# A change to a kernel

A Trainium2 kernel in Tile. Each change is traced through the code before it is run; then its result is given, and at the end why.

## The kernel

This version passes the check below. Parts that the changes do not touch are left out, as marked.

~~~python
from contextlib import ExitStack
import concourse.bass as bass
import concourse.tile as tile
from concourse import mybir
from concourse.bass import ds
from concourse._compat import with_exitstack
from concourse.masks import make_identity
F32 = mybir.dt.float32
BF16 = mybir.dt.bfloat16
F16 = mybir.dt.float16
I32 = mybir.dt.int32
AF = mybir.ActivationFunctionType
OP = mybir.AluOpType
AX = mybir.AxisListType
ENG = mybir.EngineType
P = 128
EPS = 1e-5
class _Kernel:
    def __init__(self, ctx, tc, a, out):
        self.ctx, self.tc, self.nc, self.a, self.out = ctx, tc, tc.nc, a, out
        self.N, self.D = a["x"].shape
        self.E = a["src"].shape[0]
        self.NT = -(-self.N // P)
        self.NP = self.NT * P
# ... lines 25 to 30 left out
        most = self.SC * P + self.NT * (self.CH - 1)
        self.NK = -(-most // (P * self.CH)) * self.CH
        pad = self.NS * (self.CH - 1)
        self.tiles = []
# ... lines 35 to 43 left out
        self.half = self.N // 2
        self.main = ctx.enter_context(tc.tile_pool(name="main", bufs=1))
        self.work = ctx.enter_context(tc.tile_pool(name="work", bufs=2))
        self.psum = ctx.enter_context(
            tc.tile_pool(name="psum", bufs=1, space=bass.MemoryType.PSUM)
        )
        self.dram = ctx.enter_context(
            tc.tile_pool(name="dram", bufs=1, space=bass.MemoryType.DRAM)
# ... lines 52 to 54 left out
    def ps_b(self, name):
        return self.psum.tile([P, 512], F32, tag="B", name=name, bufs=4)
# ... lines 57 to 59 left out
    def load_values(self, row, engine, most):
        loads, values = self.nc.values_load_multi_w_load_instructions(
            row, engines=[engine], min_val=0, max_val=most,
            skip_runtime_bounds_check_because="the row is clamped", bass_reorder=False,
        )
        for ins in loads:
            self.tc.keep_in_program_order(ins)
        return values
    def constants(self):
# ... lines 69 to 73 left out
        self.before = c.tile([P, P], F32, name="before")
        nc.gpsimd.affine_select(
            out=self.before, in_=self.ones, compare_op=OP.is_ge, fill=0.0, base=-1,
            pattern=[[1, P]], channel_multiplier=-1,
# ... lines 78 to 82 left out
        nc.gpsimd.iota(iota_i, pattern=[[1, 512]], base=0, channel_multiplier=0)
        self.iota = c.tile([P, 512], F32, name="iota")
        nc.vector.tensor_copy(self.iota, iota_i)
        part_i = self.work.tile([P, 1], I32, name="part_i", bufs=1)
        nc.gpsimd.iota(part_i, pattern=[[1, 1]], base=0, channel_multiplier=1)
        self.pcols = c.tile([P, 3], F32, name="pcols")
        for i, v in enumerate((1.0, 0.0, float(P))):
# ... lines 90 to 92 left out
        nc.gpsimd.affine_select(
            out=self.norow, in_=self.ones[:, 0:1], compare_op=OP.is_ge, fill=0.0,
            base=-(self.N - (self.NT - 1) * P), pattern=[[1, 1]], channel_multiplier=1,
        )
    def load_x(self):
        nc, NT = self.nc, self.NT
# ... lines 99 to 107 left out
    def layer_norm(self, name):
        xn = self.normed(name)
        self.norm_tiles(xn, 0, self.NT)
        return xn
    def normed(self, name):
        return self.main.tile([P, self.NT, self.D], F32, tag="xn", name=name)
    def norm_tiles(self, xn, t0, t1):
        nc = self.nc
        mv = self.work.tile([P, self.NT, 2], F32, name="ln_mv", bufs=2)
        for t in range(t0, t1):
            st = self.work.tile([P, 6], F32, name="ln_st", bufs=4)
            nc.vector.bn_stats(st, self.x[:, t, :])
            nc.vector.bn_aggr(mv[:, t, :], st)
        rs = self.work.tile([P, self.NT], F32, name="ln_rs", bufs=2)
        nc.scalar.activation(rs[:, t0:t1], mv[:, t0:t1, 1], AF.Sqrt, bias=self.eps)
        nc.vector.reciprocal(rs[:, t0:t1], rs[:, t0:t1])
        for t in range(t0, t1):
            nc.vector.tensor_scalar(
                xn[:, t, :], self.x[:, t, :], mv[:, t, 0:1], rs[:, t : t + 1],
                op0=OP.subtract, op1=OP.mult,
            )
    def transposed(self, src, n, name, evac=None):
        nc, c = self.nc, n // P
        pt = self.ps_b(f"ps_{name}")
        for i in range(c):
            nc.tensor.transpose(pt[:, i * P : (i + 1) * P], src[:, i * P : (i + 1) * P], self.ident)
        dst = self.work.tile([P, c, P], F32, tag=f"T{c}", name=name, bufs=3)
        (evac or nc.scalar.copy)(dst.rearrange("p c q -> p (c q)"), pt[:, :n])
        return dst
    def ranked(self, pool, key, nb, cols, tiles, name):
        nc = self.nc
        cum = pool.tile([P, nb, cols], F32, name=f"{name}_cum")
        cnt = pool.tile([P, nb], F32, name=f"{name}_cnt")
        for b in range(nb):
            nc.vector.tensor_tensor_scan(
                cum[:, b, :], self.ones_row[:, :cols], key(b), 0.0, op0=OP.mult, op1=OP.add
            )
        nc.vector.tensor_copy(cnt, cum[:, :, cols - 1])
        ps = self.ps_b(f"{name}_ps")
        nc.tensor.matmul(ps[:, :nb], self.before, cnt, start=True, stop=True)
        ps2 = self.ps_b(f"{name}_ps2")
        nc.tensor.matmul(ps2[:, :nb], self.ones, cnt, start=True, stop=True)
        n_i = pool.tile([P, nb], I32, name=f"{name}_ni")
        nc.vector.tensor_scalar(n_i, ps2[:, :nb], float(P - 1), None, op0=OP.add)
        nc.vector.tensor_scalar(n_i, n_i, 7, None, op0=OP.logical_shift_right)
        n_f = pool.tile([P, nb], F32, name=f"{name}_nf")
        nc.vector.tensor_copy(n_f, n_i)
        end = pool.tile([P, nb], F32, name=f"{name}_end")
        nc.vector.tensor_tensor_scan(
            end, self.ones_row[:, :nb], n_f, 0.0, op0=OP.mult, op1=OP.add
        )
        base = pool.tile([P, nb], F32, name=f"{name}_base")
        nc.vector.tensor_sub(base, end, n_f)
        nc.vector.tensor_scalar(base, base, float(P), -1.0, op0=OP.mult, op1=OP.add)
        nc.vector.tensor_add(base, base, ps[:, :nb])
        for b in range(nb):
            nc.scalar.activation(
                cum[:, b, :], cum[:, b, :], AF.Identity, bias=base[:, b : b + 1]
            )
        bk = pool.tile([1, tiles], F32, name=f"{name}_bk")
        nc.vector.memset(bk, 0.0)
        for b in range(nb - 1):
# ... lines 170 to 176 stand in the diff
        engine.memset(dst, pad)
        done = 0
        for n in (96, rows - 96):
            nc.sync.dma_start(
                dst[done : done + n, :],
                src[done * EC : (done + n) * EC].rearrange("(p t) -> p t", t=EC),
            )
            done += n
        if rest:
            nc.sync.dma_start(
                dst[rows : rows + 1, :rest], src[rows * EC : self.E].rearrange("(p t) -> p t", p=1)
            )
    def sort_constants(self, c):
        nc, EC, NT = self.nc, self.EC, self.NT
        NS, C, NK = self.NS, self.SC, self.NK
        def row(name, pattern, n, dt, base=0, mult=0):
            i = rows.tile([P, n], I32, tag="row_i", name=f"{name}_i", bufs=1)
            nc.gpsimd.iota(i, pattern=pattern, base=base, channel_multiplier=mult)
# ... lines 195 to 197 left out
        J, KC = self.SJ, NK // self.CH
        with self.tc.tile_pool(name="rows", bufs=1) as rows:
            num_p = row("num_p", [[1, P], [0, J]], P * J, F16)
            num_k = row("num_k", [[1, NK], [0, J]], NK * J, F16)
            self.chunk_no = row("chunk_no", [[0, NS], [P, KC], [1, 1]], NS * KC, F32, mult=1)
            self.tile_no = row("tile_no", [[P, 4], [1, 1]], 4, F32, mult=1)
            self.start_no = row("start_no", [[self.tiles[0] * P // self.CH, NT]], NT, F32)
        self.room = c.tile([P, NT], F32, name="room")
        nc.vector.memset(self.room, float(self.tiles[0] * P // self.CH))
        nc.vector.memset(self.room[:, NT - 1 :], float(self.tiles[-1] * P // self.CH))
        self.num_p = num_p.rearrange("p (r j) -> p r j", j=J)
        self.num_k = num_k.rearrange("p (r j) -> p r j", j=J)
        def starts(name, n, step):
            t = c.tile([P, n], F32, name=name)
            nc.gpsimd.memset(t, 1.0)
            nc.gpsimd.memset(t.rearrange("p (a b) -> p a b", b=step)[:, :, 0:1], 0.0)
# ... lines 214 to 221 left out
        self.ident_h = self.main.tile([P, P], F16, name="ident_h")
        nc.vector.tensor_copy(self.ident_h, self.ident)
    def edge_table(self, name, V):
        nc, CH, n = self.nc, self.CH, self.MT + self.OT
        trash = self.NS * P * (self.NK // CH)
        tab = self.dram.tile([n * P // CH + trash, CH * V], F16, name=f"{name}_tab")
        with self.tc.tile_pool(name=f"{name}_init", bufs=1) as pool:
            z = pool.tile([P, P * V], F16, name=f"{name}_z")
            nc.gpsimd.memset(z, 0.0)
            rows = tab[: n * P // CH, :].rearrange("(k a) c -> k (a c)", a=P // CH)
            for k in range(0, n, P):
                m = min(P, n - k)
                nc.sync.dma_start(rows[k : k + m, :], z[:m, :])
        return tab
    def zero_sums(self, name, W):
        nc = self.nc
        sums = self.dram.tile([self.NT, P, W], F32, name=name)
        with self.tc.tile_pool(name=f"{name}_init", bufs=1) as pool:
# ... lines 240 to 245 left out
    def sort_edges(self, pool, rp, name, seg, other, value, bits, tab, help, roomy):
        nc, tc, EC, NT, MT, OT = self.nc, self.tc, self.EC, self.NT, self.MT, self.OT
        NS, C, NK, CH, J = self.NS, self.SC, self.NK, self.CH, self.SJ
        KC, PT = NK // CH, P // CH
        assert CH == 8 and PT == 16
        V = tab.shape[1] // CH
        st = {}
        def tl(shape, dt, nm, at=rp, **kw):
            return at.tile(shape, dt, name=f"{name}_{nm}", **kw)
        def tmp(dt, nm="tmp"):
            return rp.tile([P, EC], dt, tag="row", name=f"{name}_{nm}", bufs=16 if roomy else 7)
        def load_in():
            seg_i = tmp(I32, "seg")
            self.load_edges(seg_i, seg, self.NP, help)
            oth_i = tmp(I32, "oth")
            self.load_edges(oth_i, other, 0, help)
            val = tmp(F32 if bits else I32, "val")
# ... lines 263 to 286 left out
        def places():
# ... lines 288 to 291 left out
            for b0 in range(0, NT, piece):
# ... lines 293 to 299 left out
                hv = hot.rearrange("p b (s t) -> p b s t", t=C)
# ... lines 301 to 313 left out
            ni = small("ni", dt=I32)
# ... lines 315 to 324 left out
            ti = small("ti", NT, I32)
# ... lines 326 to 334 left out
            base = small("base")
# ... lines 336 to 343 left out
            for b in range(NT):
# ... lines 345 to 348 left out
                cum = tmp(F32, "cum")
# ... lines 350 to 393 left out
            at = tl([P, NS, KC], F32, "at")
# ... lines 395 to 422 left out
            bk = tl([P, 4], F32, "bk")
# ... lines 424 to 429 left out
            pi = tmp(I32)
# ... lines 431 to 443 left out
        sent = []
        def move(s, mp):
            pp, kp, dig, to = st["pp"], st["kp"], st["dig"], st["to"]
            ps = self.ps_b(f"{name}_mv")
            for j0 in range(0, C, J):
                t0 = s * C + j0
                hp = tl([P, P, J], F16, "hp", mp, bufs=3)
# ... lines 451 to 454 left out
                hk = tl([P, NK, J], F16, "hk", mp, bufs=2)
# ... lines 456 to 482 left out
        def load():
            nb, m = self.KB, MT // self.KB
            st["idx"] = self.main.tile([P, MT], I32, tag="idx", name=f"{name}_idx")
            st["row"] = self.main.tile([P, MT], F32, tag="row", name=f"{name}_row")
            st["val"] = self.main.tile([P, MT], F32, tag="val", name=f"{name}_val")
            wide = [self.dram.tile([MT, P], BF16, name=f"{name}_w{i}") for i in range(1 + (not bits))]
            with tc.tile_pool(name=f"{name}_back", bufs=1) as bp:
                tk = bp.tile([P, nb, P, V], F16, name=f"{name}_tk")
                rows = tab[: MT * PT, :].rearrange("(k a) (e v) -> k (a e) v", a=PT, v=V)
                for i in range(nb):
                    ld = nc.sync.dma_start(tk[:m, i], rows[i * m : (i + 1) * m])
                    for s in sent:
                        tc.add_manual_dep(
                            ld.ins, s.ins.name,
                            mybir.DependencyInfo(
                                mybir.DependencyClass.Sync, mybir.DependencyReason.DATA
                            ),
                            reason="sorted records",
                        )
                def turned(v):
                    pt = self.psum.tile([P, 1024], F16, tag="B", name=f"{name}_pt", bufs=4)
                    for i in range(nb):
                        nc.tensor.transpose(
                            pt[:, i * P : i * P + m], tk[:m, i, :, v], self.ident_h[:m, :m]
                        )
                    return pt[:, : nb * P].rearrange("p (i k) -> p i k", k=P)[:, :, :m]
                def kept(t):
                    return t.rearrange("p (i k) -> p i k", k=m)
                nc.vector.tensor_scalar(
                    kept(st["idx"]), turned(0), float(self.half), None, op0=OP.add
                )
                nc.vector.tensor_scalar(kept(st["row"]), turned(1), -1.0, None, op0=OP.add)
                for i, w in enumerate(wide):
                    wb = bp.tile([P, nb, P], BF16, name=f"{name}_wb{i}")
                    nc.vector.tensor_copy(wb[:m], tk[:m, :, :, 1 + i])
                    nc.sync.dma_start(w.rearrange("(i k) p -> k i p", k=m), wb[:m])
                if bits:
                    d = [bp.tile([P, MT], I32, name=f"{name}_d{v}") for v in range(3)]
                    for v in range(3):
                        nc.vector.tensor_copy(kept(d[v]), turned(2 + v))
                    self.join_bits(st["val"].bitcast(I32), d)
                else:
                    nc.vector.tensor_copy(kept(st["val"]), turned(2))
            st["wide"] = wide
            return st
# ... lines 528 to 549 left out
    def edges_beyond(self, name, st, table, width, near, W, message, sums):
        nc, tc, V, nv = self.nc, self.tc, st["V"], near.shape[2]
        PT = P // self.CH
        more = nc.values_load(
            st["more"][0:1, 0:1], min_val=0, max_val=self.OT,
            skip_runtime_bounds_check_because="the edges are that many at most",
# ... lines 556 to 559 left out
        with tc.If(more > 0):
            with tc.tile_pool(name=f"{name}_far", bufs=1) as pool:
# ... lines 562 to 565 left out
                with tc.For_i(0, more) as k:
                    rec = tl("rec", [V], F16)
                    nc.sync.dma_start(rec, recs[ds(k, 1)].rearrange("o p v -> p (o v)"))
                    bk = pool.tile([1, 1], I32, name=f"{name}_b")
# ... lines 570 to 580 left out
                    rows = tl("rows", [width])
                    nc.gpsimd.indirect_dma_start(
                        out=rows, out_offset=None, in_=table,
                        in_offset=bass.IndirectOffsetOnAxis(ap=idx[:, 0:1], axis=0),
# ... lines 585 to 610 left out
    def edge_stages(self, pool, st, table, width, into, near, others, messages, W, sums, finish):
# ... lines 612 to 620 left out
            src = st["wide"][i][self.first[b] : self.first[b] + self.tiles[b], :]
# ... lines 622 to 626 left out
        def gather(g, b, k, n, head, last):
            if head:
                now[b] = [spread(i, b) for i in range(len(st["wide"]))]
            rows = pool.tile([P, G, into], F32, name="rows", bufs=3)
            for j in range(n):
                nc.gpsimd.indirect_dma_start(
                    out=rows[:, j, :width], out_offset=None, in_=table,
                    in_offset=bass.IndirectOffsetOnAxis(
# ... lines 635 to 684 left out
    def pipelined(self, stages, fill=()):
        groups, done = self.edge_groups(), {}
        fill = iter(fill)
        for step in range(len(groups) + len(stages) - 1):
# ... lines 689 to 696 left out
    def heads_features(self):
        nc, a, NT, D = self.nc, self.a, self.NT, self.D
        H, _, O = a["L0_gnn_Ws"].shape
        self.H, self.O = H, O
        HO, C = H * O, D // P
# ... lines 702 to 712 left out
        with self.tc.tile_pool(name="feat", bufs=2) as pool:
# ... lines 714 to 732 left out
            for t0 in range(0, NT, 5):
                f = pool.tile([P, 5, HO + 2 * H], F32, name="f0")
                n = min(5, NT - t0)
                for t in range(t0, t0 + n):
                    xt = self.transposed(xn[:, t, :], D, "x_t")
                    pf = self.ps_b("ps_f0")
# ... lines 739 to 746 left out
    def heads_edges(self, st, fill, done):
        nc, NT, H, O, G, MT = self.nc, self.NT, self.H, self.O, self.GRP, self.MT
# ... lines 749 to 755 left out
        def far(pool, rows, near, val, oh):
# ... lines 757 to 759 left out
            nc.vector.tensor_add(s, s, rows[:, HO:])
            nc.vector.tensor_scalar(s, s, -1.0 / 20.0, 0.0, op0=OP.mult, op1=OP.min)
            msg = pool.tile([P, W], F32, name="far_m0")
            nc.scalar.activation(msg[:, HO:], s, AF.Exp)
            nc.vector.tensor_tensor(
                msg[:, :HO].rearrange("p (h o) -> p h o", o=O),
                rows[:, :HO].rearrange("p (h o) -> p h o", o=O),
                msg[:, HO:, None].to_broadcast([P, H, O]), op=OP.mult,
# ... lines 768 to 770 left out
        with self.tc.tile_pool(name="edge0", bufs=2) as pool:
# ... lines 772 to 776 left out
            def messages(k, n, rows, near, oh):
                s = pool.tile([P, G, H], F32, name="s0")
                s = s[:, :n, :]
                nc.vector.tensor_add(s, near[:, :n, :], rows[:, :n, HO:])
                nc.vector.tensor_add(s, s, own[:, k : k + n, :])
                nc.vector.tensor_scalar(s, s, -1.0 / 20.0, 0.0, op0=OP.mult, op1=OP.min)
# ... lines 783 to 786 left out
                nc.vector.tensor_tensor(
                    msg[:, :n, :HO].rearrange("p j (h o) -> p j h o", o=O),
                    rows[:, :n, :HO].rearrange("p j (h o) -> p j h o", o=O),
                    w[:, :, :, None].to_broadcast([P, n, H, O]), op=OP.mult,
                )
                return oh, msg
            def finish(b, acc):
# ... lines 794 to 798 left out
                nc.vector.tensor_tensor(v, v, r[:, :, None].to_broadcast([P, H, O]), op=OP.mult)
# ... lines 800 to 803 left out
            ), fill)
    def gate(self, pool):
        nc, a, NT, D = self.nc, self.a, self.NT, self.D
        NE = a["L0_ffn_w1"].shape[0]
        C = D // P
        assert NT * NE <= 512
        self.xtab = self.dram.tile([self.NP, D], F32, name="xtab")
        xv = self.xtab.rearrange("(t p) d -> p t d", p=P)
        gw = pool.tile([P, C, NE], F32, name="gw")
        nc.sync.dma_start(gw, a["L0_ffn_gate_w"].rearrange("(c p) e -> p c e", p=P))
        self.gate_b = pool.tile([P, NE], F32, name="gb")
        self.row_bcast(self.gate_b, a["L0_ffn_gate_b"], NE)
        self.logits = pool.tile([P, NT, NE], F32, name="logits")
        xn = self.normed("xn1")
        ends = list(range(5, NT - 4, 5)) + [NT - 2, NT]
        def done(b):
# ... lines 820 to 822 left out
            t0, t1 = ends[i - 1] if i else 0, b + 1
            self.norm_tiles(xn, t0, t1)
            nc.sync.dma_start(xv[:, t0:t1, :], xn[:, t0:t1, :])
            pl = self.ps_b("ps_logit")
            for t in range(t0, t1):
                xt = self.transposed(xn[:, t, :], D, "x_t")
                for c in range(C):
                    nc.tensor.matmul(
                        pl[:, (t - t0) * NE : (t - t0 + 1) * NE], xt[:, c, :], gw[:, c, :],
                        start=(c == 0), stop=(c == C - 1),
                    )
            nc.vector.tensor_tensor(
                self.logits[:, t0:t1, :],
                pl[:, : (t1 - t0) * NE].rearrange("p (t e) -> p t e", e=NE),
                self.gate_b[:, None, :].to_broadcast([P, t1 - t0, NE]), op=OP.add,
            )
        return done
    def experts(self, fill):
        nc, tc, a, NT, D = self.nc, self.tc, self.a, self.NT, self.D
        NE, _, HID = a["L0_ffn_w1"].shape
# ... lines 843 to 851 stand in the diff
            def col(name, dt=F32):
                return pool.tile([P, NT], dt, name=name, bufs=1)
            def wide(v):
                return v[:, :, None].to_broadcast(sh)
            m = col("m")
            nc.vector.tensor_reduce(m, pr, AX.X, OP.max)
            nc.vector.tensor_sub(pr, pr, wide(m))
            nc.scalar.activation(pr, pr, AF.Exp)
            nc.vector.tensor_reduce(m, pr, AX.X, OP.add)
            nc.vector.reciprocal(m, m)
            nc.vector.tensor_mul(pr, pr, wide(m))
            ie = self.iota[:, None, :NE].to_broadcast(sh)
            hot, top = [], []
            tmp = big("tmp")
            for i in range(2):
                v, ix, oh = col(f"top{i}"), col(f"ix{i}"), big(f"hot{i}")
                nc.vector.tensor_reduce(v, pr, AX.X, OP.max)
                nc.vector.tensor_tensor(tmp, pr, wide(v), op=OP.is_lt)
                nc.vector.scalar_tensor_tensor(
                    tmp, tmp, float(NE), ie, op0=OP.mult, op1=OP.add
                )
                nc.vector.tensor_reduce(ix, tmp, AX.X, OP.min)
                nc.vector.tensor_scalar(ix, ix, float(NE - 1), None, op0=OP.min)
                nc.vector.tensor_tensor(oh, ie, wide(ix), op=OP.is_equal)
                if i == 0:
                    nc.vector.scalar_tensor_tensor(
                        pr, oh, -2.0, pr, op0=OP.mult, op1=OP.add
                    )
                hot.append(oh)
                top.append(v)
            gs = col("gs")
            nc.vector.tensor_add(gs, top[0], top[1])
            nc.vector.reciprocal(gs, gs)
            for v in top:
# ... lines 886 to 892 stand in the diff
            nc.gpsimd.iota(ni, pattern=[[1, RT], [0, J]], base=0, channel_multiplier=0)
            num_r = pool.tile([P, RT, J], F16, name="num_r", bufs=1)
# ... lines 895 to 904 stand in the diff
            for i in range(2):
                pos = col(f"pos{i}")
# ... lines 907 to 913 stand in the diff
            bits = pool.tile([P, NC], I32, name="place_c", bufs=1)
            nc.vector.tensor_scalar(bits, pi, 7, None, op0=OP.logical_shift_right)
            nc.vector.tensor_copy(hi, bits)
            pw = self.ps_b("ps_who")
            for j0 in range(0, NC, J):
                n = min(J, NC - j0)
                hp = pool.tile([P, P, J], F16, name="who_p")
                nc.vector.tensor_tensor(
                    hp[:, :, :n], self.num_p[:, :, :n],
                    lo[:, None, j0 : j0 + n].to_broadcast([P, P, n]), op=OP.is_equal,
                )
                hk = pool.tile([P, RT, J], F16, name="who_k")
                nc.vector.tensor_tensor(
# ... lines 927 to 946 stand in the diff
                for i, w in enumerate(("L0_ffn_w1", "L0_ffn_w2")):
                    nc.sync.dma_start(
                        w12[:, i],
                        a[w][ds(e, 1)].rearrange("o (c p) h -> p (o c) h", p=P),
                    )
                w3 = pool.tile([P, HC, D], F32, name="w3", bufs=4)
# ... lines 953 to 964 stand in the diff
                for i in range(2):
                    for c in range(C):
                        nc.tensor.matmul(
                            ph[:, i * HID : (i + 1) * HID], xt[:, c, :], w12[:, i, c, :],
                            start=(c == 0), stop=(c == C - 1),
                        )
                hid = pool.tile([P, HID], F32, name="hid")
                nc.scalar.activation(hid, ph[:, :HID], AF.Silu)
                nc.vector.tensor_mul(hid, hid, ph[:, HID : 2 * HID])
                live[k] = w3, hid
            def turned(k):
                w3, hid = live.pop(k)
                live[k] = w3, self.transposed(hid, HID, "h_t")
            def result(k):
                w3, ht = live.pop(k)
                py = self.ps_b("ps_y")
                for c in range(HC):
# ... lines 982 to 1015 stand in the diff
        self.R, self.W1 = R, D + 1
        W3 = a["L1_gnn_W3"].shape[0]
        self.table1 = self.dram.tile([self.NP, D + 1], F32, name="table1")
        self.near1 = self.main.tile([P, self.NB, 1], F32, name="near1")
        nc.vector.memset(self.near1, 0.0)
        RC = -(-R // P)
        self.rel_w = self.main.tile([P, RC, D + 1], F32, name="rel_w")
# ... lines 1023 to 1038 stand in the diff
                wx[:, :, :D], a["L1_gnn_weight_neighbor"].rearrange("(c p) d -> p c d", p=P)
            )
            for i in range(2):
                nc.vector.tensor_copy(wx[:, :, D + i], wv[:, i * C : (i + 1) * C])
            rt = pool.tile([P, C, R], F32, name="rt", bufs=1)
            for r0 in range(0, R, P):
                n = min(P, R - r0)
                re = pool.tile([P, D], F32, name="re")
                nc.sync.dma_start(re[:n, :], a["L1_gnn_rel_emb"][r0 : r0 + n, :])
                pt = self.ps_b("ps_rt")
# ... lines 1049 to 1053 left out
            for r0 in range(0, R, P):
                n = min(P, R - r0)
                pw = self.ps_b("ps_rw")
                for c in range(C):
                    nc.tensor.matmul(
                        pw[:n, :D], rt[:, c, r0 : r0 + n], wx[:, c, :D],
                        start=(c == 0), stop=(c == C - 1),
                    )
                nc.vector.tensor_copy(self.rel_w[:n, r0 // P, :D], pw[:n, :D])
                pc = self.ps_b("ps_rc")
                for c in range(C):
                    nc.tensor.matmul(
                        pc[:n, 0:1], rt[:, c, r0 : r0 + n], wv[:, 2 * C + c : 2 * C + c + 1],
# ... lines 1067 to 1069 left out
                nc.vector.memset(rs, 0.0)
                nc.vector.tensor_copy(rs[:n, 0:1], pc[:n, 0:1])
                self.parts(
                    [self.rel_p[:, r0 // P, q, :] for q in range(3)], rs[:, 0:1], rs[:, 1:2]
                )
            ps = self.ps_b("ps_rs")
            for c in range(C):
                nc.tensor.matmul(
                    ps[:, :R], wv[:, 2 * C + c : 2 * C + c + 1].to_broadcast([P, P]), rt[:, c, :],
# ... lines 1079 to 1100 stand in the diff
        W, R0 = D + 1 + R, D + 1
        def weight(al, s, t):
            nc.vector.scalar_tensor_tensor(s, s, 0.01, s, op0=OP.mult, op1=OP.max)
            nc.scalar.activation(al, s, AF.Exp)
            nc.vector.reciprocal(t, al)
            nc.vector.tensor_mul(al, al, t)
        def far(pool, rows, near, val, oh):
            msg = pool.tile([P, W], F32, name="far_m1")
            s = pool.tile([P, 3], F32, name="far_s1")
            nc.vector.scalar_tensor_tensor(
                msg[:, R0:], self.iota[:, :R], val, self.rel_s,
                op0=OP.is_equal, op1=OP.mult, accum_out=s[:, 0:1],
            )
            nc.vector.tensor_add(s[:, 0:1], s[:, 0:1], near)
            nc.vector.tensor_add(s[:, 0:1], s[:, 0:1], rows[:, D:])
            weight(s[:, 1:2], s[:, 0:1], s[:, 2:3])
            nc.vector.tensor_scalar(msg[:, R0:], self.iota[:, :R], val, None, op0=OP.is_equal)
            nc.vector.tensor_copy(msg[:, :R0], rows)
            nc.vector.tensor_scalar(oh, oh, s[:, 1:2], None, op0=OP.mult)
            return msg
        self.edges_beyond("s1", st, self.table1, R0, self.near1, W, far, self.sums1)
        with self.tc.tile_pool(name="edge1", bufs=2) as pool:
            near = pool.tile([P, NT, 3, 1], BF16, name="near1p", bufs=1)
            tmp = pool.tile([P, NT, 1], F32, name="near1t", bufs=1)
            self.parts([near[:, :, q, :] for q in range(3)], self.near1[:, :NT, :], tmp)
# ... lines 1126 to 1128 left out
            def messages(k, n, rows, near, oh):
                s = pool.tile([P, 3, G], F32, name="s1")
                nc.vector.tensor_add(s[:, 0, :n], near[:, :n, 0], rows[:, :n, D])
                weight(s[:, 1, :n], s[:, 0, :n], s[:, 2, :n])
                sh = [P, n, R]
                nc.vector.tensor_tensor(
                    rows[:, :n, R0:], self.numbers[:, None, :R].to_broadcast(sh),
                    st["val"][:, k : k + n, None].to_broadcast(sh), op=OP.is_equal,
# ... lines 1137 to 1142 left out
                return ow, rows
            def finish(t, acc):
                pt = self.ps_b("ps_cnt")
                rc = [(r0, min(P, R - r0)) for r0 in range(0, R, P)]
                ct = pool.tile([P, len(rc), P], F32, name="ct")
                for i, (r0, n) in enumerate(rc):
# ... lines 1149 to 1151 left out
                    nc.scalar.copy(ct[:n, i, :], pt[:n, i * P : (i + 1) * P])
                pr = self.ps_b("ps_rel")
# ... lines 1154 to 1158 left out
                ht = self.transposed(self.h1[:, t, :], D, "x_t")
                pw = self.ps_b("ps_loop")
                for c in range(C):
                    nc.tensor.matmul(
                        pw[:, : 2 * D], ht[:, c, :], lw[:, c].rearrange("p i d -> p (i d)"),
                        start=(c == 0), stop=(c == C - 1),
                    )
                xt = self.x[:, t, :]
                v = pool.tile([P, D], F32, name="agg")
                nc.vector.tensor_add(v, acc[:, :D], pr[:, :D])
                nc.vector.scalar_tensor_tensor(xt, v, 0.0, xt, op0=OP.max, op1=OP.add)
# ... lines 1170 to 1172 left out
                for i in range(2):
                    nc.vector.scalar_tensor_tensor(
                        xt, pw[:, i * D : (i + 1) * D], has[:, i : i + 1], xt,
                        op0=OP.mult, op1=OP.add,
                    )
            others = [(self.pcols[:, 1 + i : 2 + i], self.rel_p[:, i]) for i in range(-(-R // P))]
            self.pipelined(self.edge_stages(
                pool, st, self.table1, R0, W, near, others, messages, W, self.sums1, finish
            ))
    def depths(self):
        nc, a, N, NT, D = self.nc, self.a, self.N, self.NT, self.D
        HID = a["L1_ffn_w1"].shape[1]
        C, HC = D // P, HID // P
        kk = max(1, int(0.5 * N))
        kk = kk - 1 if kk > 1 else 1
        with self.tc.tile_pool(name="ffn", bufs=2) as pool:
# ... lines 1189 to 1206 left out
            for t in range(NT):
                junk = pool.tile([P, D], F32, name="junk")
                nc.vector.scalar_tensor_tensor(
                    junk, z[:, t, :], 1.0, wr, op0=OP.mult, op1=OP.mult,
                    accum_out=wc[:, t : t + 1],
# ... lines 1212 to 1214 left out
            for t in range(0, NT, 4):
                n = min(4, NT - t)
                pw = self.ps_b("ps_row")
# ... lines 1218 to 1223 left out
            after = pool.tile([P, P], F32, name="after", bufs=1)
            nc.gpsimd.affine_select(
                out=after, in_=self.ones, compare_op=OP.is_ge, fill=0.0, base=-1,
                pattern=[[-1, P]], channel_multiplier=1,
# ... lines 1228 to 1230 left out
            for t in range(NT):
                w = wc[:, t : t + 1]
                lo, hi = t * P, min(N, (t + 1) * P)
                for i, (s, e, op) in enumerate(((0, lo, OP.is_ge), (lo, N, OP.is_gt))):
                    if e > s:
                        cmp = pool.tile([P, N], mybir.dt.bfloat16, name="cmp")
                        nc.vector.tensor_scalar(
                            cmp[:, s:e], wrow[:, s:e], w, None, op0=op, op1=OP.add,
                            accum_out=rank[:, t, i : i + 1],
                        )
                eq = pool.tile([P, P], F32, name="eq")
                nc.vector.scalar_tensor_tensor(
                    eq[:, : hi - lo], wrow[:, lo:hi], w, after[:, : hi - lo],
                    op0=OP.is_equal, op1=OP.mult, accum_out=rank[:, t, 2:3],
# ... lines 1245 to 1247 left out
            nc.vector.scalar_tensor_tensor(cf, cf, float(kk), wc, op0=OP.is_lt, op1=OP.mult)
            for t0 in range(0, NT, 4):
                nt = min(4, NT - t0)
                zt = pool.tile([P, C, 512], F32, name="zt4")
                for c in range(C):
                    pz = self.ps_b("ps_z")
                    for i in range(nt):
                        nc.tensor.transpose(
                            pz[:, i * P : (i + 1) * P], z[:, t0 + i, c * P : (c + 1) * P], self.ident
                        )
                    nc.scalar.copy(zt[:, c, : nt * P], pz[:, : nt * P])
                h = pool.tile([P, HC, 512], F32, name="h4")
                for f in range(HC):
                    ph = self.ps_b("ps_hid")
# ... lines 1262 to 1269 left out
                for i in range(nt):
                    t = t0 + i
                    py = self.ps_b("ps_out")
# ... lines 1273 to 1279 left out
                    nc.vector.scalar_tensor_tensor(
                        o, o, cf[:, t : t + 1], z[:, t, :], op0=OP.mult, op1=OP.add
# ... lines 1282 to 1285 left out
    def run(self):
# ... lines 1287 to 1293 left out
        with tc.tile_pool(name="sort_c", bufs=1) as consts:
            self.sort_constants(consts)
            with tc.tile_pool(name="sort0", bufs=1) as pool:
                with tc.tile_pool(name="rank0", bufs=1) as rank:
                    ranking, steps, load = self.sort_edges(
# ... lines 1299 to 1304 left out
                with tc.tile_pool(name="move0", bufs=1) as moves:
                    for step in steps:
                        step(moves)
                self.sums0 = self.zero_sums("sums0", self.D + a["L0_gnn_Ws"].shape[0])
                self.sums1 = self.zero_sums("sums1", self.D + 1 + a["L1_gnn_rel_emb"].shape[0])
            self.heads_features()
            st = load()
            with tc.tile_pool(name="sort1", bufs=1) as pool:
                with tc.tile_pool(name="rank1", bufs=1) as rank:
                    ranking, steps, load = self.sort_edges(
                        pool, rank, "s1", a["dst"], a["src"], a["edge_type_200"], False, tab1,
                        nc.vector, False,
# ... lines 1317 to 1325 stand in the diff
    _Kernel(ctx, tc, a, out).run()
_INS = [
    "x", "src", "dst", "edge_type_200", "edge_weight",
    "L0_gnn_Ws", "L0_gnn_bs", "L0_gnn_aw", "L0_gnn_ab",
    "L0_ffn_gate_w", "L0_ffn_gate_b", "L0_ffn_w1", "L0_ffn_w2", "L0_ffn_w3",
    "L1_gnn_rel_emb", "L1_gnn_weight_neighbor", "L1_gnn_a", "L1_gnn_W3",
    "L1_gnn_loop_weight", "L1_gnn_evolve_loop_weight",
    "L1_ffn_wr", "L1_ffn_br", "L1_ffn_w1", "L1_ffn_b1", "L1_ffn_w2", "L1_ffn_b2",
]
_OUTS = [((3125, 256), "float32")]
def kernel(**inputs):
# ... lines 1337 to 1350 left out
    for i, (shape, dtype) in enumerate(_OUTS):
        dt = _mybir.dt.from_np(_np.dtype(dtype))
        outs.append(nc.dram_tensor(f"out_{i}_dram", shape, dt, kind="ExternalOutput").ap())
# ... lines 1354 to 1356 left out
    got = tuple(r.results[0][f"out_{i}_dram"] for i in range(len(_OUTS)))
    return got[0]
~~~

## The check

Each version is built for the chip and then run in the instruction-level simulator with its race detector on. The run must end, and the outputs must be finite and agree with the reference within bounds. A version can fail by a data race, a semaphore race, a deadlock, NaN or inf, wrong values, a read of memory that it has not written, or a refusal by the build. The simulator fills memory that was never written with NaN and refuses most reads of bytes that still belong to an earlier tile. Tile gives a tile its slot at its first write; tiles of one tag take their slots in the order in which the code first writes them, while other ready work may be reordered; a deadlock over slots is found when the kernel is built. The race detector takes semaphore waits and drains, with what follows from them, as order. Queue order serves between TensorE's matmuls and transposes, except in the row-tile case below; on another engine it does not order a compute instruction's write after an earlier compute instruction's read, whatever the distance. It also counts as data races, when nothing orders them, two engines on one PSUM bank and 32-partition quadrant, reads included; two matmuls from different row tiles of one tiling mode into one bank and quadrant; and two Pool instructions in which different Q7 cores both read or both write the same 16 partitions, the cores being counted from each operand's start partition. A wait on an engine's compute instruction covers its earlier compute instructions. Most reads of SBUF or PSUM bytes last written under another tensor's name are refused, padding included.

## Change 1, to the kernel above

~~~diff
--- before.py
+++ after.py
@@ -170,7 +170,7 @@
             nc.vector.scalar_tensor_tensor(
                 bk, self.iota[0:1, :tiles], end[0:1, b : b + 1], bk, op0=OP.is_ge, op1=OP.add
             )
-        return cum, bk
+        return cum, bk, end
     def load_edges(self, dst, src, pad, engine):
         nc, EC = self.nc, self.EC
         rows, rest = divmod(self.E, EC)
@@ -843,9 +843,10 @@
         C, HC = D // P, HID // P
         RT = (2 * self.NP + NE * (P - 1)) // P
         J = self.SJ
+        UT = RT
         with tc.tile_pool(name="moe", bufs=2) as pool:
             xtab, pr = self.xtab, self.logits
-            ytab = self.dram.tile([P * RT, D], F32, name="ytab")
+            ytab = self.dram.tile([3 * self.NP, D], F32, name="ytab")
             sh = [P, NT, NE]
             def big(name):
                 return pool.tile(sh, F32, name=name, bufs=1)
@@ -886,7 +887,7 @@
                 nc.vector.tensor_mul(v, v, gs)
             both = big("both")
             nc.vector.tensor_add(both, hot[0], hot[1])
-            cum, bk = self.ranked(pool, lambda e: both[:, :, e], NE, NT, RT, "moe")
+            cum, bk, end = self.ranked(pool, lambda e: both[:, :, e], NE, NT, RT, "moe")
             cumv = cum.rearrange("p e t -> p t e")
             NC = 2 * NT
             ni = pool.tile([P, RT * J], I32, name="num_ri", bufs=1)
@@ -895,10 +896,12 @@
             nc.vector.tensor_copy(num_r.rearrange("p r j -> p (r j)"), ni)
             ti = pool.tile([P, 2, NT], I32, name="tok_i", bufs=1)
             nc.gpsimd.iota(ti, pattern=[[0, 2], [P, NT]], base=0, channel_multiplier=1)
-            tok = pool.tile([P, NC], F16, name="tok", bufs=1)
+            tok = pool.tile([P, 2, NC], F16, name="tok", bufs=1)
             nc.vector.tensor_scalar(
-                tok, ti.rearrange("p i t -> p (i t)"), -float(self.half), None, op0=OP.add
-            )
+                tok[:, 0, :], ti.rearrange("p i t -> p (i t)"), -float(self.half), None, op0=OP.add
+            )
+            for i in range(2):
+                nc.vector.memset(tok[:, 1, i * NT : (i + 1) * NT], float(1 + i))
             lo = pool.tile([P, NC], F16, name="lo", bufs=1)
             hi = pool.tile([P, NC], F16, name="hi", bufs=1)
             pi = pool.tile([P, NC], I32, name="place", bufs=1)
@@ -907,7 +910,6 @@
                 nc.vector.tensor_mul(tmp, hot[i], cumv)
                 nc.vector.tensor_reduce(pos, tmp, AX.X, OP.add)
                 nc.vector.tensor_copy(pi[:, i * NT : (i + 1) * NT], pos)
-            place = [pi[:, i * NT : (i + 1) * NT] for i in range(2)]
             bits = pool.tile([P, NC], I32, name="place_b", bufs=1)
             nc.vector.tensor_scalar(bits, pi, P - 1, None, op0=OP.bitwise_and)
             nc.vector.tensor_copy(lo, bits)
@@ -927,20 +929,38 @@
                     hk[:, :, :n], num_r[:, :, :n],
                     hi[:, None, j0 : j0 + n].to_broadcast([P, RT, n]), op=OP.is_equal,
                 )
+                hv = pool.tile([P, RT, 2, J], F16, name="who_v")
                 nc.vector.tensor_tensor(
-                    hk[:, :, :n], hk[:, :, :n],
-                    tok[:, None, j0 : j0 + n].to_broadcast([P, RT, n]), op=OP.mult,
+                    hv[:, :, :, :n], hk[:, :, None, :n].to_broadcast([P, RT, 2, n]),
+                    tok[:, None, :, j0 : j0 + n].to_broadcast([P, RT, 2, n]), op=OP.mult,
                 )
                 for j in range(n):
                     nc.tensor.matmul(
-                        pw[:, :RT], hp[:, :, j], hk[:, :, j],
+                        pw[:, : 2 * RT], hp[:, :, j], hv[:, :, :, j].rearrange("p r v -> p (r v)"),
                         start=(j0 + j == 0), stop=(j0 + j == NC - 1),
                     )
+            pv = pw[:, : 2 * RT].rearrange("p (r v) -> p v r", v=2)
             who = pool.tile([P, RT], I32, name="who", bufs=1)
-            nc.vector.tensor_scalar(who, pw[:, :RT], float(self.half), None, op0=OP.add)
+            nc.vector.tensor_scalar(who, pv[:, 0, :], float(self.half), None, op0=OP.add)
+            back = pool.tile([P, RT], I32, name="back", bufs=1)
+            wf = pool.tile([P, RT], F32, name="who_f", bufs=1)
+            nc.vector.tensor_copy(wf, who)
+            nc.vector.scalar_tensor_tensor(
+                back, pv[:, 1, :], float(self.NP), wf, op0=OP.mult, op1=OP.add
+            )
+            if UT < RT:
+                tiles_used = pool.tile([1, 1], I32, name="tiles_used", bufs=1)
+                nc.vector.tensor_copy(tiles_used, end[0:1, NE - 1 : NE])
             expert = pool.tile([1, RT], I32, name="expert", bufs=1)
             nc.vector.tensor_copy(expert, bk)
             live = {}
+            rows, sent = {}, []
+            def fetch(k):
+                rows[k] = pool.tile([P, D], F32, name="xg", bufs=4)
+                nc.gpsimd.indirect_dma_start(
+                    out=rows[k], out_offset=None, in_=xtab,
+                    in_offset=bass.IndirectOffsetOnAxis(ap=who[:, k : k + 1], axis=0),
+                )
             def come(k):
                 e = self.load_values(expert[0:1, k : k + 1], ENG.SP, NE - 1)[0]
                 w12 = pool.tile([P, 2, C, HID], F32, name="w12", bufs=3)
@@ -953,12 +973,8 @@
                 nc.sync.dma_start(
                     w3, a["L0_ffn_w3"][ds(e, 1)].rearrange("o (c p) d -> p (o c) d", p=P)
                 )
-                xg = pool.tile([P, D], F32, name="xg", bufs=4)
-                nc.gpsimd.indirect_dma_start(
-                    out=xg, out_offset=None, in_=xtab,
-                    in_offset=bass.IndirectOffsetOnAxis(ap=who[:, k : k + 1], axis=0),
-                )
-                live[k] = w12, w3, self.transposed(xg, D, "x_t", evac=nc.vector.tensor_copy)
+                xt = self.transposed(rows.pop(k), D, "x_t", evac=nc.vector.tensor_copy)
+                live[k] = w12, w3, xt
             def hidden(k):
                 w12, w3, xt = live.pop(k)
                 ph = self.ps_a("ps_h")
@@ -982,34 +998,67 @@
                     nc.tensor.matmul(
                         py[:, :D], ht[:, c, :], w3[:, c, :], start=(c == 0), stop=(c == HC - 1)
                     )
-                y = pool.tile([P, D], F32, name="y")
+                y = pool.tile([P, D], F32, name="y", bufs=3)
                 nc.vector.tensor_copy(y, py[:, :D])
-                nc.scalar.dma_start(ytab[k * P : (k + 1) * P, :], y)
-            per = -(-len(fill) // RT)
-            come(0)
-            for k in range(RT + 1):
-                if k > 0:
-                    turned(k - 1)
-                if k + 1 < RT:
-                    come(k + 1)
-                if k < RT:
-                    hidden(k)
-                if k > 0:
-                    result(k - 1)
-                for step in fill[k * per : (k + 1) * per]:
-                    step()
-            for t in range(NT):
+                d = nc.gpsimd.indirect_dma_start(
+                    out=ytab, out_offset=bass.IndirectOffsetOnAxis(ap=back[:, k : k + 1], axis=0),
+                    in_=y, in_offset=None,
+                )
+                if sent:
+                    tc.declare_no_dep(d.ins, group="y_sent", reason="other tokens")
+                tc.add_to_no_dep_group("y_sent", d.ins)
+                sent.append(d)
+            def tiles(k0, k1):
+                fetch(k0)
+                fetch(k0 + 1)
+                come(k0)
+                for k in range(k0, k1 + 1):
+                    if k > k0:
+                        turned(k - 1)
+                    if k + 2 < k1:
+                        fetch(k + 2)
+                    if k + 1 < k1:
+                        come(k + 1)
+                    if k < k1:
+                        hidden(k)
+                    if k > k0:
+                        result(k - 1)
+                    if fill:
+                        fill.pop(0)()
+            fill = fill + [lambda: self.relations_weights(pool)]
+            assert len(fill) < UT
+            tiles(0, UT)
+            if UT < RT:
+                used = nc.values_load(
+                    tiles_used[0:1, 0:1], min_val=0, max_val=RT,
+                    skip_runtime_bounds_check_because="the choices fill that many at most",
+                )
+                with tc.If(used > UT):
+                    tiles(UT, RT)
+            yv = ytab.rearrange("(i t p) d -> p i t d", p=P, t=NT)
+            for t0 in range(0, NT, 5):
+                m = min(5, NT - t0)
                 for i in range(2):
-                    yg = pool.tile([P, D], F32, name="yg", bufs=6)
-                    nc.gpsimd.indirect_dma_start(
-                        out=yg, out_offset=None, in_=ytab,
-                        in_offset=bass.IndirectOffsetOnAxis(ap=place[i][:, t : t + 1], axis=0),
-                    )
-                    nc.vector.scalar_tensor_tensor(
-                        self.x[:, t, :], yg, top[i][:, t : t + 1], self.x[:, t, :],
-                        op0=OP.mult, op1=OP.add,
-                    )
-    def relations_features(self):
+                    yg = pool.tile([P, 2, C, HID], F32, tag="w12", name="yg", bufs=3)
+                    yg = yg.rearrange("p i c h -> p (i c h)")[:, : 5 * D].rearrange(
+                        "p (t d) -> p t d", d=D
+                    )
+                    ld = nc.sync.dma_start(yg[:, :m, :], yv[:, 1 + i, t0 : t0 + m, :])
+                    for s in sent:
+                        tc.add_manual_dep(
+                            ld.ins, s.ins.name,
+                            mybir.DependencyInfo(
+                                mybir.DependencyClass.Sync, mybir.DependencyReason.DATA
+                            ),
+                            reason="results of a token",
+                        )
+                    for t in range(t0, t0 + m):
+                        nc.vector.scalar_tensor_tensor(
+                            self.x[:, t, :], yg[:, t - t0, :], top[i][:, t : t + 1],
+                            self.x[:, t, :], op0=OP.mult, op1=OP.add,
+                        )
+                self.relations_features(pool, t0, t0 + m)
+    def relations_weights(self, pool):
         nc, a, NT, D = self.nc, self.a, self.NT, self.D
         C = D // P
         R = a["L1_gnn_rel_emb"].shape[0]
@@ -1023,16 +1072,17 @@
         nc.vector.memset(self.rel_w[:, :, D:], 1.0)
         self.rel_p = self.main.tile([P, RC, 3, 1], BF16, name="rel_p")
         self.rel_s = self.main.tile([P, R], F32, name="rel_s")
-        with self.tc.tile_pool(name="rel", bufs=2) as pool:
-            w3 = pool.tile([P, W3 // P, W3], F32, name="w3a", bufs=1)
-            nc.sync.dma_start(w3, a["L1_gnn_W3"].rearrange("(c p) j -> p c j", p=P))
+        if True:
             av = pool.tile([P, W3], F32, name="av", bufs=1)
             self.row_bcast(av, a["L1_gnn_a"], W3)
             wv = pool.tile([P, W3 // P], F32, name="wv", bufs=1)
+            wide = a["L1_gnn_W3"].rearrange("(c p) j -> p c j", p=P)
             for c in range(W3 // P):
+                w3 = pool.tile([P, C * C, D], F32, tag="w3", name="w3a", bufs=4)
+                w3 = w3.rearrange("p c d -> p (c d)")[:, :W3]
+                nc.sync.dma_start(w3, wide[:, c, :])
                 nc.vector.scalar_tensor_tensor(
-                    w3[:, c, :], w3[:, c, :], 1.0, av, op0=OP.mult, op1=OP.mult,
-                    accum_out=wv[:, c : c + 1],
+                    w3, w3, 1.0, av, op0=OP.mult, op1=OP.mult, accum_out=wv[:, c : c + 1]
                 )
             wx = pool.tile([P, C, D + 2], F32, name="wx", bufs=1)
             nc.sync.dma_start(
@@ -1079,22 +1129,23 @@
                     start=(c == 0), stop=(c == C - 1),
                 )
             nc.vector.tensor_copy(self.rel_s, ps[:, :R])
-            self.h1 = self.layer_norm("xn2")
-            t1v = self.table1.rearrange("(t p) c -> p t c", p=P)
-            for t0 in range(0, NT, 5):
-                f = pool.tile([P, 5, D + 2], F32, name="f1")
-                n = min(5, NT - t0)
-                for t in range(t0, t0 + n):
-                    xt = self.transposed(self.h1[:, t, :], D, "x_t")
-                    pf = self.ps_b("ps_f1")
-                    for c in range(C):
-                        nc.tensor.matmul(
-                            pf[:, : D + 2], xt[:, c, :], wx[:, c, :],
-                            start=(c == 0), stop=(c == C - 1),
-                        )
-                    nc.vector.tensor_copy(f[:, t - t0, :], pf[:, : D + 2])
-                nc.vector.tensor_copy(self.near1[:, t0 : t0 + n, :], f[:, :n, D + 1 :])
-                nc.sync.dma_start(t1v[:, t0 : t0 + n, :], f[:, :n, : D + 1])
+            self.h1 = self.normed("xn2")
+            self.wx = wx
+    def relations_features(self, pool, t0, t1):
+        nc, D, C, wx = self.nc, self.D, self.D // P, self.wx
+        self.norm_tiles(self.h1, t0, t1)
+        f = pool.tile([P, 5, D + 2], F32, name="f1")
+        for t in range(t0, t1):
+            xt = self.transposed(self.h1[:, t, :], D, "x_t")
+            pf = self.ps_b("ps_f1")
+            for c in range(C):
+                nc.tensor.matmul(
+                    pf[:, : D + 2], xt[:, c, :], wx[:, c, :], start=(c == 0), stop=(c == C - 1)
+                )
+            nc.scalar.copy(f[:, t - t0, :], pf[:, : D + 2])
+        nc.vector.tensor_copy(self.near1[:, t0:t1, :], f[:, : t1 - t0, D + 1 :])
+        t1v = self.table1.rearrange("(t p) c -> p t c", p=P)
+        nc.scalar.dma_start(t1v[:, t0:t1, :], f[:, : t1 - t0, : D + 1])
     def relations_edges(self, st):
         nc, a, NT, D, R, G, MT = self.nc, self.a, self.NT, self.D, self.R, self.GRP, self.MT
         C = D // P
@@ -1317,9 +1368,10 @@
                     )
                     self.heads_edges(st, ranking, self.gate(pool))
                 with tc.tile_pool(name="move1", bufs=1) as moves:
-                    self.experts([lambda f=f: f(moves) for f in steps])
-        self.relations_features()
-        self.relations_edges(load())
+                    def back():
+                        self.st1 = load()
+                    self.experts([lambda f=f: f(moves) for f in steps] + [back])
+        self.relations_edges(self.st1)
         self.depths()
 @with_exitstack
 def kernel_body(ctx: ExitStack, tc: tile.TileContext, a: dict, out: bass.AP):
~~~

### Trace

1. Hunks in order.
- `ranked` also returns `end` ([P, NE] F32).
- `ytab` grows from P*RT rows to 3*NP rows.
- `tok` becomes [P, 2, NC] F16; its second plane holds 1.0 or 2.0.
- `place` goes. `hv` [P, RT, 2, J] enters, and the who-matmul writes 2*RT columns of one tag B bank.
- `back` [P, RT] I32 and `wf` are new. `tiles_used` exists only if UT < RT.
- The gather moves to `fetch`, two tiles ahead, tag xg, bufs=4.
- `y` gets bufs=3 and leaves by an indirect scatter on gpsimd into `ytab`, under `declare_no_dep`.
- The loop becomes `tiles(0, UT)`, with one fill step per trip.
- The final reads become ten direct loads into tag w12, with manual dependencies on `sent`.
- `relations_weights` runs as a fill step, with `w3a` in tag w3. `relations_features` runs per group of five tiles.
- `load()` for s1 runs as a fill step named `back`.

2. Numbers. The output is (3125, 256), so N=3125, D=256, NT=25, NP=3200, half=1562 and NC=50. `RT = (2 * self.NP + NE * (P - 1)) // P`. NE is not printed; `NT * NE <= 512` bounds it by 20. For NE=8, RT = 7416 // 128 = 57, so 2*RT = 114 columns. For NE=20, RT=69 and 2*RT=138. Both fit in one 512-column bank.

3. Are the encoded values exact? Token minus half runs from -1562 to 1637, below 2048 in magnitude, so F16 holds it. The second plane is 1 or 2. Each used place has one match, so fp32 PSUM receives the exact value. `back` is `v * 3200 + who`, from 3200 up to 9599 for used places, within 9600 rows. Values close.

4. Are the operands legal? `hv[:, :, :, j]` has steps 2J for r and J for v, so "p (r v)" merges into one step J. The product has three free dimensions, as the message multiply in `heads_edges` has. `back` reads one PSUM tensor, `pv[:, 1, :]`, and one SBUF tensor, `wf`, which keeps the single PSUM input rule. `wf` is copied from `who` just before. Closed.

5. What do unused places hold? No one-hot matches there, so both planes of `pw` are 0. Then `who` = 0 + 1562, and `back` = 0*3200 + 1562 = 1562. The gather index is in bounds. Every unused place scatters its row to `ytab` row 1562. Regions 1 and 2 start at rows 3200 and 6400, so this row is never read and cannot spoil a value.

6. How many unused places are there? All 3200 tokens, pads included, take two places: 6400 of 57*128 = 7296 for NE=8, leaving 896. Each expert's last tile usually has some, and tiles beyond the sum of ceilings consist of them alone. With eight remainders averaging half a tile, about 54 tiles are used, and tiles 54, 55 and 56 write only row 1562. The exact split depends on data.

7. Are those scatters ordered? Trip k writes `y` on DVE, then Pool issues scatter k. For every scatter after the first, `tc.declare_no_dep(d.ins, group="y_sent", reason="other tokens")` removes the edge to earlier members. With y at bufs=3, the copy for y(k+3) waits for scatter k, which orders k before k+3. Between k and k+1 the slots differ, so that wait is absent. Could the gathers order them? `fetch(k + 2)` writes xg from xtab and touches neither y(k) nor ytab; its slot waits on the PE transpose of an older xg. Could the queue? The Trainium skill's DMA page says two DMAs through the same engine or queue are not ordered in their writes; only a completion semaphore gives that. So scatters 54, 55 and 56 can write row 1562 with no printed wait between them.

8. Does the stated reason cover this? "other tokens" holds for rows 3200 and up, which are distinct. It does not hold for row 1562. The edge table of the passing code reserves `trash = self.NS * P * (self.NK // CH)` rows and numbers them with `chunk_no` at `mult=1`, room for separate trash rows. No comparable numbering is added here. The same DMA page also says that indices repeated in one scatter leave one writer's data; that alone would not spoil the output here, because the row is unread. The unordered write pair remains a finding, provided the race detector follows the runtime rows.

9. Are the final loads ordered? `ld` gets Sync edges to every member of `sent`, so all 57 scatters finish first. Regions 1 and 2 are fully written: each token, pads included, has both choices. `yv` with "(i t p)" gives row i*3200 + t*128 + p, matching `back`. Closed by the `for s in sent:` loop.

10. Slots. In the code's order xg holds k+1 and k+2 at most, two of four. w12 holds two of three. At the weights step w3(k) and w3(k+1) are live, and six `w3a` tiles (W3 = 3D = 768, from the 2*C+c indexing) pass through the other slots. Could `w3a` number 2 wait for `result(k)`, whose ps_b tiles come later in tag B than `ps_rw`? With strict rotation that would be a cycle. Tile allocates from a free pool, and each `w3a` is released after its DVE product, so two free slots suffice. Closed.

11. `load()` in a fill step follows all move steps, so `sent` of the sorter is complete. Its idx, row and val tags replace layer 0's, whose readers ended in `heads_edges`. `xn2` reuses the xn slot after the gate's reads. `assert len(fill) < UT` needs NS, which is left out. The SBUF sum of moe, moves and back pools cannot be formed because HID, J, KB and the move tiles are not fully printed.

12. `relations_features` reads `self.x` after both additions of its tiles, because it is called after the i loop. `yg` needs 4*HID >= 1280; HID is not printed, but 512 would fit, since `ph` uses `2 * HID` columns.

13. Weighing. Values, slots and the final loads close. The one access left open is the scatter to shared row 1562 by neighbouring tiles, with its dependency removed and no completion wait between them. It is expected for ordinary routing, especially in the empty last tiles. The unseen space sum and the detector's treatment of runtime indices are the remaining doubts. A data race on `ytab` is the forecast.

Verdict before the run: it fails with a data race (chance of passing: 40 in 100).

### Result

The version failed with a data race.

~~~text
RaceCondition: Single-core race (core 0)
WRITE(ytab_6633) without proper synchronization with prior op WRITE(ytab_6633) that updates DMASW2_49 to 1232, but this WRITE only waited on DMASW2_49 >= 1216. Both are SDMA packets (numbered per (queue, engine) ring, over the whole run, in the order their producers registered them): prior is packets on SWDGE queue 0 (qPoolDynamic) engines 0,1,2,3,4,5,6,7,8,9,10,11,12,13,14,15 (#609 on engine 0); current is packets on SWDGE queue 0 (qPoolDynamic) engines 8,9,10,11,12,13,14,15 (#613 on engine 0): the two DMAs spray these bytes over their engines differently (or the simulator does not know which [cut]
Prior Instruction I-8704 :  PL DMACopy wait:S[DVE_49]>=1841 out=[dt.float32@ytab_6633_set:[[256, 9600], [1, 256]]] in=[dt.float32@y_8700_set:[[256, 128], [1, 256]], dt.int32@back_6857_set+16:[[65, 128], [1, 1]], R[Pool_last_index_8702]] queue=qPoolDynamic mode=Copy oob_is_err=True cce_op=AluOpType.bypass single_packet=False ant_dge_precooked=False  update:S[DMASW2_49]+=16
Current Instruction I-8788 :  PL DMACopy wait:S[DVE_49]>=1847 out=[dt.float32@ytab_6633_set:[[256, 9600], [1, 256]]] in=[dt.float32@y_8784_set:[[256, 128], [1, 256]], dt.int32@back_6857_set+18:[[65, 128], [1, 1]], R[Pool_last_index_8786]] queue=qPoolDynamic mode=Copy oob_is_err=True cce_op=AluOpType.bypass single_packet=False ant_dge_precooked=False  update:S[DMASW6_49]+=16
~~~

## Trying a fix

Steps 5, 7 and 8 found it. Row pitch 65 gives RT = 65; `back` offsets 16 and 18 name scatters I-8704 and I-8788, two trips apart, inside the three `y` slots. Their common row is likely 1562. Each unused place needs its own unread `ytab` row.

~~~diff
--- before.py
+++ after.py
@@ -847,5 +847,5 @@
         with tc.tile_pool(name="moe", bufs=2) as pool:
             xtab, pr = self.xtab, self.logits
-            ytab = self.dram.tile([3 * self.NP, D], F32, name="ytab")
+            ytab = self.dram.tile([3 * self.NP + P * RT, D], F32, name="ytab")
             sh = [P, NT, NE]
             def big(name):
@@ -945,5 +945,14 @@
             back = pool.tile([P, RT], I32, name="back", bufs=1)
             wf = pool.tile([P, RT], F32, name="who_f", bufs=1)
-            nc.vector.tensor_copy(wf, who)
+            nc.gpsimd.iota(
+                back, pattern=[[P, RT]], base=3 * self.NP - self.half, channel_multiplier=1
+            )
+            nc.vector.tensor_copy(wf, back)
+            nc.vector.scalar_tensor_tensor(
+                wf, pv[:, 1, :], 0.0, wf, op0=OP.is_equal, op1=OP.mult
+            )
+            nc.vector.scalar_tensor_tensor(
+                wf, pv[:, 0, :], float(self.half), wf, op0=OP.add, op1=OP.add
+            )
             nc.vector.scalar_tensor_tensor(
                 back, pv[:, 1, :], float(self.NP), wf, op0=OP.mult, op1=OP.add
@@ -1036,5 +1045,5 @@
                 with tc.If(used > UT):
                     tiles(UT, RT)
-            yv = ytab.rearrange("(i t p) d -> p i t d", p=P, t=NT)
+            yv = ytab[: 3 * self.NP, :].rearrange("(i t p) d -> p i t d", p=P, t=NT)
             for t0 in range(0, NT, 5):
                 m = min(5, NT - t0)
~~~

An unused place now scatters to row 9600 + 128k + p, at most 17919 of 17920, while used places keep rows 3200 to 9599. No two scatters then share a row, so the removed dependency is sound. The integers stay exact in F32 and no SBUF tile is added. The remaining risk is a fault behind trip 18, in the final loads or table writes, which the stopped run may not have reached. Chance of passing: 82 in 100.

The patched version passed the check.

The patched version passes, so no second fault shows in the fill steps, final loads or table writes; it was not run on a chip. The patch cures the fault: rows become disjoint and `declare_no_dep` stays, so no overlap between scatters is given up. It costs 8320 more DRAM rows in `ytab`. The hunks were tested only together. No run printed the row hit, but the patch moves only the unused places, all of which wrote row 1562 before, so the shared row was 1562.

## Why change 1 failed

The deciding rule is the one that the trace takes from the DMA page of the Trainium skill: two DMAs on one queue are not ordered in their writes, and only the full completion count gives that order. Before the change, nothing was scattered into `ytab`: tile k was stored at `ytab[k * P : (k + 1) * P, :]`, so no two tiles shared a row, filled or not.

On a chip the failing version's output should be unharmed by this: row 1562 is never read, since `yv[:, 1 + i, ...]` starts at row 3200. Only the checker objects; no chip run exists.

The trace in hindsight. Steps 5 and 7 decided it. False: step 9, "all 57 scatters finish first"; the row step of `back` gives RT=65 (NE=16), so 65. Steps 6 and 7 rested on the guess NE=8: "tiles 54, 55 and 56 write only row 1562" holds for RT=57 alone. With 16 experts the same estimate gives about 58 used tiles and 7 empty, and the reported pair is 16 and 18. The result settles step 8's proviso: the detector follows runtime rows, since distinct rows pass with the dependency still removed. The patched version also builds with the `w3a` slots of step 10 unchanged, and it adds no SBUF tile, so the sum that step 11 could not form does fit.

To carry over. When a change scatters padded tiles by computed index and declares the scatters independent, compute the index of the unfilled places as well as the real ones, and check that no two scatters within the buffer depth share a row, even one never read.
